# A change to a kernel

A Trainium2 kernel in raw Bass. Each change is traced through the code before it is run; then its result is given, and at the end why.

## The inputs

From the reference program:

~~~python
kernel_name = 'mk_adaln_d1_jaxref_r4_d2d41f'
~~~

The reference program's inputs, by name, type and shape:

~~~text
L0_attn_X: float32 [4, 512, 512]
L0_attn_W_in: float32 [512, 1536]
L0_attn_b_in: float32 [1536]
L0_attn_W_out: float32 [512, 512]
L0_attn_b_out: float32 [512]
L0_attn_gamma: float32 [512]
L0_attn_beta: float32 [512]
L0_ffn_W_up: float32 [512, 512]
L0_ffn_W_down: float32 [512, 512]
L0_ffn_W_gate: float32 [8, 512]
L0_ffn_W_expert: float32 [512, 512]
L0_c: float32 [4, 512]
L0_wmod: float32 [512, 3072]
~~~

## The kernel

This version passes the check below. Parts that the changes do not touch are left out, as marked.

~~~python
import concourse.bass as bass
from concourse import mybir
from contextlib import ExitStack
P = 128
B, S, D = 4, 512, 512
NT = S // P
NC = D // P
ROT = D // 4
NE = 8
NCOMP = 6
EPS = 1e-5
MIN_GATE = 0.25
# ... lines 13 to 15 left out
WK, WV, WQ, WO = range(4)
WUP, WEXP, WDOWN = WK, WV, WQ
KV_BANKS = ((0, 1), (2, 3))
Q_BANKS = (4, 5, 0, 1)
O_BANKS = (2, 3, 4, 5)
U_BANKS = (4, 5)
E_BANKS = (0, 1, 2, 3)
D_BANKS = (4, 5)
T_BANKS = (6, 7)
SMALL_BANK = 7
def build(nc, X, cols, ident, rot, w, wmod, brow, out):
# ... lines 27 to 34 left out
    ROW_CA, ROW_SA, ROW_GA, ROW_GB = range(4)
    mod_rows = nc.dram_tensor("mod_rows", (4, B, D), f32, kind="Internal").ap()
    ctx = ExitStack()
    with ctx:
        def sb(name, shape, dt=f32):
            return ctx.enter_context(nc.sbuf_tensor(name, shape, dt))
        def sem(name):
            return ctx.enter_context(nc.semaphore(name))
        w_hi = sb("w_hi", [P, 4, NC, D], f32r)
        w_lo = sb("w_lo", [P, 4, NC, D], f32r)
        wg_r = sb("wg_r", [P, NC, 2 * NE], f32r)
        stage = sb("stage", [P, 2, NC * D])
        t_hi = sb("t_hi", [P, NC, S], f32r)
        t_lo = sb("t_lo", [P, NC, S], f32r)
        g_hi = sb("g_hi", [P, NC, S], f32r)
        g_lo = sb("g_lo", [P, NC, S], f32r)
        xs = sb("xs", [P, B * NT * D])
        h1 = sb("h1", [P, NT * D])
        z = sb("z", [P, NT, D])
        ca_bc = sb("ca_bc", [P, D])
        sa_bc = sb("sa_bc", [P, D])
        gate_bc = sb("gate_bc", [P, B * D])
        bkv_bc = sb("bkv_bc", [P, 2, D])
        bo_bc = sb("bo_bc", [P, D])
        rot_sb = sb("rot_sb", [P, NT, 2 * ROT])
        kv = sb("kv", [P, 2, 2, D])
        prod = sb("prod", [P, D + 2 * ROT])
        cross = sb("cross", [P, 2 * ROT])
        acc = sb("acc", [P, D + 2 * ROT])
# ... lines 64 to 71 stand in the diff
        ones = sb("ones", [1, P])
        xnm = sb("xnm", [P, NT])
        fold = sb("fold", [P, 2, ROT])
        pair = sb("pair", [P, 2, ROT])
        expo = sb("expo", [P, NT])
        sc = sb("sc", [P, NC * B])
        sc_t = sb("sc_t", [P, 3, NC * B])
        cb_col = sb("cb_col", [P, B * NC])
# ... lines 80 to 84 left out
        hst = sb("hst", [P, NT, 6])
        hmv = sb("hmv", [P, NT, 2])
        hve = sb("hve", [P, NT])
        hrs = sb("hrs", [P, NT])
        hnm = sb("hnm", [P, NT])
        nsq = sb("nsq", [P, 2, 2])
        rnm = sb("rnm", [P, 2, 2])
        wgt = sb("wgt", [P, 2])
# ... lines 93 to 98 stand in the diff
        tdif = sb("tdif", [P, NT, 2])
        tex = sb("tex", [P, NT, 2])
# ... lines 101 to 104 left out
        ps = ctx.enter_context(nc.psum_tensor("ps", [P, 8, 512], f32))
        col_in = sem("col_in")
        const_in = sem("const_in")
        x_in = sem("x_in")
        wm_in = [sem(f"wm_in{i}") for i in range(NCOMP)]
        ca_w = [sem(f"ca_w{k}") for k in range(NC)]
        sa_w = [sem(f"sa_w{k}") for k in range(NC)]
        w_in = [sem(f"w_in{i}") for i in range(7)]
        row_out = sem("row_out")
        ca_in = sem("ca_in")
# ... lines 115 to 117 left out
        cst = sem("cst")
        c_exp = sem("c_exp")
        c_steps = sem("c_steps")
        wg_hi_s = sem("wg_hi_s")
        mod_ps = sem("mod_ps")
# ... lines 123 to 129 stand in the diff
        xnm_s = sem("xnm_s")
        xn_s = sem("xn_s")
        scaled0_s = sem("scaled0_s")
        scaled_s = sem("scaled_s")
        h1_s = sem("h1_s")
        hst_s, hmv_s, hve_s, hrs_s, hnm_s = (sem(n) for n in ("hst_s", "hmv_s", "hve_s", "hrs_s", "hnm_s"))
        z_s = sem("z_s")
        t_ps, t_full, t_his, t_los = (sem(n) for n in ("t_ps", "t_full", "t_his", "t_los"))
# ... lines 138 to 144 left out
        lg_ps, lg_s, top_s, ex_s, rsum_s = (sem(n) for n in ("lg_ps", "lg_s", "top_s", "ex_s", "rsum_s"))
# ... lines 146 to 152 left out
        def wait(eng, s, v):
            if not (isinstance(v, int) and v <= 0):
                eng.wait_ge(s, v)
        def tok(b, t):
            return bass.ds((b * NT + t) * D, D)
        def x_slot(b):
            return xs[:, b * NT * D:(b + 1) * NT * D]
# ... lines 160 to 168 stand in the diff
            for k in range(NC):
                sp.dma_start(x_slot(2)[:, k * D:(k + 1) * D], wmod[1][:, k * D:(k + 1) * D]).then_inc(ca_w[k], 16)
# ... lines 171 to 204 stand in the diff
                             x_batch[bass.ds(b + 1, 1)].rearrange("o p t d -> (o p) t d")).then_inc(x_in, 16)
# ... lines 206 to 217 stand in the diff
                             mod_rows[ROW_GB, b:b + 1, :].to_broadcast([P, D])).then_inc(gb_in, 16)
            with sp.Fori(0, B * NT) as i:
# ... lines 220 to 224 left out
        def _(pool):
            def power(dst, src, n, s):
                nc.gpsimd.tensor_tensor(dst, src, expo[:, 0:n], ALU.pow).then_inc(s, 1)
# ... lines 228 to 237 stand in the diff
                pool.wait_ge(rnm_s, b * NT + t + 1 + FREE_RNM)
                nc.gpsimd.tensor_tensor(wgt[:, t % 2:t % 2 + 1], rnm[:, t % 2, 0:1], rnm[:, t % 2, 1:2],
                                        ALU.mult).then_inc(wgt_s, 1)
            def residual(g, t):
                base = (g * NT + t) * 3
                h = h1[:, t * D:(t + 1) * D]
                pool.wait_ge(z_s, g * NT + t + 1)
                nc.gpsimd.tensor_tensor(h, h, bo_bc[:], ALU.add).then_inc(r_s, 1)
                wait_apart(pool, r_s, base + 1)
                nc.gpsimd.tensor_tensor(h, h, gate_bc[:, bass.ds(g * D, D)], ALU.mult).then_inc(r_s, 1)
                wait_apart(pool, r_s, base + 2)
                nc.gpsimd.tensor_tensor(xs[:, tok(g, t)], xs[:, tok(g, t)], h, ALU.add).then_inc(r_s, 1)
            def attention_out(b, t):
# ... lines 251 to 253 left out
                nc.gpsimd.tensor_tensor(xs[:, tok(b, t)], xs[:, tok(b, t)], tmp[:, t % 2, :], ALU.add).then_inc(x2_s, 1)
            def scale_rows(g, t):
                pool.wait_ge(xn_s, g * NT + t + 1)
                pool.wait_ge(r_s, ((g - 1) * NT + t + 1) * 3)
                if t == 0:
# ... lines 259 to 290 stand in the diff
            def ffn_out(b, t):
                n = b * NT + t
# ... lines 293 to 299 stand in the diff
                ffn_out(B - 1, t)
        @block.scalar
        def _(act):
            def split_hi(i):
                act.wait_ge(w_in[i], 16)
                if i == 4:
# ... lines 306 to 314 stand in the diff
                for i in range(2):
                    act.wait_ge(nsq_s, (b * NT + t) * 2 + i + FREE_NSQ)
                    nc.scalar.activation(sqj[:], kv[:, t % 2, i, :], ACT.Square,
                                         accum_out=nsq[:, t % 2, i:i + 1]).then_inc(nsq_s, 1)
            def normalise_x(g):
                act.wait_ge(xnm_s, g + 1)
                wait(act, t_ps, g * NC)
# ... lines 322 to 331 stand in the diff
            def t_evac(g, c, ffn, after_q=False):
                n = g * NC + c
                act.wait_ge(t_ps, n + 1)
                if after_q and c < 2:
                    act.wait_ge(q_los, n - 1)
                else:
                    wait(act, t_los, n - 1)
                if ffn:
                    j = bass.ds((g - B) * NC + c, 1)
                    scale, bias = cb_col[:, j], sb_col[:, j]
                else:
                    scale, bias = col[:, COL_GAMMA + c:COL_GAMMA + c + 1], col[:, COL_BETA + c:COL_BETA + c + 1]
                nc.scalar.activation(full[:, c % 2, :], ps[:, T_BANKS[c % 2], :], ACT.Identity,
                                     bias=bias, scale=scale).then_inc(t_full, 1)
                act.wait_ge(t_full, n + 1)
                nc.scalar.activation(t_hi[:, c, :], full[:, c % 2, :], ACT.Copy).then_inc(t_his, 1)
            def q_evac(b, c):
                n = b * NC + c
                act.wait_ge(q_ps, n + 1)
                if c == 0:
                    act.wait_ge(ab_sb, b + 1)
                if c >= 2:
                    act.wait_ge(q_los, n - 1)
                else:
                    act.wait_ge(t_los, n + 3)
                nc.scalar.activation(full[:, c % 2, :], ps[:, Q_BANKS[c], :], ACT.Identity,
                                     bias=ab_col[:, c:c + 1], scale=a_col[:, c:c + 1]).then_inc(q_full, 1)
                act.wait_ge(q_full, n + 1)
                nc.scalar.activation(g_hi[:, c, :], full[:, c % 2, :], ACT.Copy).then_inc(q_his, 1)
            def u_evac(b, c):
                act.wait_ge(u_ps, b * NC + c + 1)
                nc.scalar.activation(g_hi[:, c, :], ps[:, U_BANKS[c % 2], :], ACT.Relu).then_inc(u_his, 1)
            def e_evac(b, t):
# ... lines 365 to 368 left out
                nc.scalar.activation(es[:, t % 2, :], ps[:, E_BANKS[t], :], ACT.Copy,
                                     scale=rsum[:, t:t + 1]).then_inc(es_s, 1)
            def attention(b, last):
                for t in range(NT):
                    norm_sums(b, t)
                    if t == 2 and not last:
# ... lines 375 to 388 stand in the diff
                    t_evac(b + 1, c, last, after_q=True)
            state = {"first": True}
# ... lines 391 to 394 left out
            act.sem_inc(nsq_s, FREE_NSQ)
            act.wait_ge(col_in, 16)
# ... lines 397 to 411 stand in the diff
            with act.Fori(0, B - 1) as b:
                attention(b, False)
# ... lines 414 to 425 stand in the diff
                            act.wait_ge(e_ps, b * NT + NT)
                        t_evac(b + B + 1, c, True)
# ... lines 428 to 437 left out
        def _(dve):
            v = nc.vector
            def split_lo(i):
# ... lines 441 to 449 stand in the diff
                for t in range(NT):
                    v.bn_stats(xst[:, t, :], xs[:, tok(g, t)]).then_inc(xst_s, 1)
# ... lines 452 to 454 left out
                dve.wait_ge(xmv_s, g * NT + NT)
                v.tensor_scalar(xve[:], xmv[:, :, 1], EPS, None, ALU.add).then_inc(xve_s, 1)
# ... lines 457 to 489 stand in the diff
                                ALU.subtract).then_inc(t_los, 1)
            def kv_rows(b, t):
                n = b * NT + t
                pair = KV_BANKS[t % 2]
                dve.wait_ge(kv_ps, n + 1)
                dve.wait_ge(nsq_s, (n - 1) * 2 + FREE_NSQ)
                v.tensor_tensor(kv[:, t % 2], ps[:, pair[0]:pair[0] + 2, :], bkv_bc[:], ALU.add).then_inc(kv_sb, 1)
            def kv_products(b, t):
                n = b * NT + t
                k, val = kv[:, t % 2, 0, :], kv[:, t % 2, 1, :]
                dve.wait_ge(kv_sb, n + 1)
                v.tensor_tensor(cross[:, 0:ROT], k[:, 0:ROT], val[:, ROT:2 * ROT], ALU.mult).then_inc(kcross, 1)
                v.tensor_tensor(cross[:, ROT:2 * ROT], k[:, ROT:2 * ROT], val[:, 0:ROT], ALU.mult).then_inc(kcross, 1)
                dve.wait_ge(kacc, n + FREE_ACC)
                v.tensor_tensor(prod[:, 0:D], k, val, ALU.mult).then_inc(kprod, 1)
                dve.wait_ge(kcross, n * 2 + 2)
                v.tensor_tensor(prod[:, D + ROT:D + 2 * ROT], cross[:, 0:ROT], cross[:, ROT:2 * ROT],
                                ALU.add).then_inc(krot, 1)
                dve.wait_ge(kprod, n + 1)
                v.tensor_tensor(prod[:, D:D + ROT], prod[:, 0:ROT], prod[:, ROT:2 * ROT], ALU.subtract).then_inc(krot, 1)
                dve.wait_ge(krot, n * 3 + 2)
                v.tensor_tensor(prod[:, D:D + 2 * ROT], prod[:, D:D + 2 * ROT], rot_sb[:, t, :],
                                ALU.mult).then_inc(krot, 1)
# ... lines 513 to 522 left out
            def a_pairs(b):
# ... lines 524 to 527 left out
                v.tensor_tensor(pair[:, 0, :], fold[:, 0, :], fold[:, 1, :], ALU.add).then_inc(afold, 1)
                v.tensor_tensor(pair[:, 1, :], fold[:, 0, :], fold[:, 1, :], ALU.subtract).then_inc(afold, 1)
            def a_evac(b):
                dve.wait_ge(a_ps, b + 1)
                v.tensor_scalar(a_col[:], ps[:, SMALL_BANK, 0:NC], 1.0 - IDENTITY_WEIGHT, IDENTITY_WEIGHT,
                                ALU.mult, ALU.add).then_inc(a_sb, 1)
                dve.wait_ge(a_sb, b + 1)
                v.tensor_tensor(ab_col[:], a_col[:], col[:, COL_BQ:COL_BQ + NC], ALU.mult).then_inc(ab_sb, 1)
            def q_split(b, c):
                dve.wait_ge(q_his, b * NC + c + 1)
                v.tensor_tensor(g_lo[:, c, :], full[:, c % 2, :], g_hi[:, c, :].bitcast(f32),
                                ALU.subtract).then_inc(q_los, 1)
            def o_evac(b, t):
# ... lines 541 to 544 left out
                v.tensor_tensor(tmp[:, t % 2, :], ps[:, O_BANKS[t], :], gate_bc[:, bass.ds(b * D, D)],
                                ALU.mult).then_inc(o_y, 1)
            def attention(b, last):
                for t in range(NT):
# ... lines 549 to 552 left out
                    if t == 0 and not last:
                        x_stats(b + 1)
# ... lines 555 to 590 stand in the diff
                dve.wait_ge(mod_sb, done + 2)
                v.scalar_tensor_tensor(g, g, -1.0, g, ALU.mult, ALU.max).then_inc(mod_sb, 1)
                dve.wait_ge(mod_sb, done + 3)
                v.tensor_scalar(g, g, MIN_GATE, None, ALU.max).then_inc(mod_sb, 1)
                dve.wait_ge(mod_sb, done + 4)
                v.scalar_tensor_tensor(g, sign, -1.0, g, ALU.add, ALU.mult).then_inc(mod_sb, 1)
            for s, n in ((kacc, FREE_ACC), (o_y, FREE_O), (d_y, FREE_DY)):
                dve.sem_inc(s, n)
            v.memset(half[:, 0:1], 1.0).then_inc(cst, 1)
            v.memset(half[:, 1:2], 0.5).then_inc(cst, 1)
            v.memset(ones[:], 1.0).then_inc(cst, 1)
            v.memset(expo[:], -0.5).then_inc(cst, 1)
            dve.wait_ge(c_exp, 1)
            v.tensor_scalar(sc_t[:, 1, :], sc_t[:, 0, :], 1.0, None, ALU.add).then_inc(c_steps, 1)
# ... lines 605 to 607 left out
            v.tensor_tensor(sc[:], sc_t[:, 2, :], col[:, COL_C:COL_C + NC * B], ALU.mult).then_inc(c_steps, 1)
            dve.wait_ge(wg_hi_s, 1)
# ... lines 610 to 649 stand in the diff
                wait_apart(dve, lg_s, b * 2 + 2)
                for t in range(NT):
                    v.max(top8[:, t, :], lg[:, t, :]).then_inc(top_s, 1)
                dve.wait_ge(top_s, b * 5 + 4)
                v.tensor_tensor(tdif[:], top8[:, :, 0:2], top8[:, :, 0:1].to_broadcast([P, NT, 2]),
                                ALU.subtract).then_inc(top_s, 1)
            def routing_sum(b):
                dve.wait_ge(ex_s, b + 1)
                v.tensor_tensor(tsum[:], tex[:, :, 0], tex[:, :, 1], ALU.add).then_inc(lg_sum, 1)
# ... lines 659 to 661 left out
                v.tensor_tensor(trw[:], tex[:], trec[:].rearrange("p (t o) -> p t o", o=1).to_broadcast([P, NT, 2]),
                                ALU.mult).then_inc(lg_sum, 1)
                dve.wait_ge(lg_sum, b * 3 + 3)
                v.tensor_tensor(rsum[:], trw[:, :, 0], trw[:, :, 1], ALU.add).then_inc(rsum_s, 1)
            def u_split(b, c):
                dve.wait_ge(u_his, b * NC + c + 1)
                v.scalar_tensor_tensor(g_lo[:, c, :], ps[:, U_BANKS[c % 2], :], 0.0, g_hi[:, c, :].bitcast(f32),
                                       ALU.max, ALU.subtract).then_inc(u_los, 1)
            def d_evac(b, t, last):
                n = b * NT + t
                y = tmp[:, t % 2, :]
# ... lines 673 to 676 left out
                v.tensor_tensor(y, ps[:, D_BANKS[t % 2], :], es[:, t % 2, :], ALU.add).then_inc(d_y, 1)
# ... lines 678 to 693 stand in the diff
                        t_split(b + B + 1, c)
# ... lines 695 to 703 left out
        def _(pe):
            mm = nc.tensor.matmul
            def three(dst, l_hi, l_lo, r_hi, r_lo, start, stop):
                mm(dst, l_hi, r_hi, start=start, stop=False)
                mm(dst, l_hi, r_lo, start=False, stop=False)
                return mm(dst, l_lo, r_hi, start=False, stop=stop)
            def mod_row(bank, src, sems):
                for k in range(NC):
                    pe.wait_ge(sems[k % len(sems)], 16)
                    last = mm(ps[0:B, bank, :], sc[:, k * B:(k + 1) * B], src[:, k * D:(k + 1) * D],
                              start=(k == 0), stop=(k == NC - 1))
                last.then_inc(mod_ps, 1)
            def mod_col(bank, src, s):
                pe.wait_ge(s, 16)
                for c in range(NC):
                    for k in range(NC):
                        last = mm(ps[:, bank, c * B:(c + 1) * B], src[:, k * D + c * P:k * D + (c + 1) * P],
                                  sc[:, k * B:(k + 1) * B], start=(k == 0), stop=(k == NC - 1))
                last.then_inc(mod_ps, 1)
            def transposes(g, c):
                if c == 0:
                    pe.wait_ge(z_s, g * NT + NT)
                wait(pe, t_full, g * NC + c - 1)
                for t in range(NT):
                    last = nc.tensor.transpose(ps[:, T_BANKS[c % 2], t * P:(t + 1) * P], z[:, t, c * P:(c + 1) * P], idn[:])
                last.then_inc(t_ps, 1)
            def kv_tile(b, t):
                if t == 1:
# ... lines 732 to 743 stand in the diff
                for k in range(NC):
                    last = three(ps[:, bank, :], w_hi[:, r, k, c * P:(c + 1) * P], w_lo[:, r, k, c * P:(c + 1) * P],
                                 t_hi[:, k, :], t_lo[:, k, :], k == 0, k == NC - 1)
                last.then_inc(s, 1)
            def a_sums(b):
                pe.wait_ge(afold, b * 3 + 3)
                a = ps[:, SMALL_BANK, :]
                mm(a[:, 0:1], pair[:, 0, :], half[:, 1:2], start=True, stop=True)
                mm(a[:, 1:2], pair[:, 1, :], half[:, 1:2], start=True, stop=True)
                mm(a[:, 2:3], acc[:, 2 * P:3 * P], half[:, 0:1], start=True, stop=True)
                mm(a[:, 3:4], acc[:, 3 * P:4 * P], half[:, 0:1], start=True, stop=True).then_inc(a_ps, 1)
            def attention(b, last):
                for t in range(NT):
                    kv_tile(b, t)
                for c in range(NC):
# ... lines 759 to 762 left out
                    if c == 0:
                        pe.wait_ge(wlo, 1)
# ... lines 765 to 767 left out
                for c in range(NC):
                    pe.wait_ge(q_los, b * NC + c + 1)
                    for t in range(NT):
                        if c == 0 and t == 0:
                            pe.wait_ge(kv_sb, b * NT + NT)
                            pe.wait_ge(wlo, 2)
                        if c == 0 and t == 3:
                            pe.wait_ge(q_los, b * NC + 2)
                        done = three(ps[:, O_BANKS[t], :], g_hi[:, c, t * P:(t + 1) * P], g_lo[:, c, t * P:(t + 1) * P],
# ... lines 777 to 787 stand in the diff
            for i in range(2):
# ... lines 789 to 801 stand in the diff
                attention(b, False)
# ... lines 803 to 814 stand in the diff
                    if c < 2:
                        pe.wait_ge(o_y, B * NT - 1 + c + FREE_O)
                        pe.wait_ge(d_y, (b * NT + c - 2) * 2 + 1 + FREE_DY)
# ... lines 818 to 823 stand in the diff
                        done = three(ps[:, E_BANKS[t], :], t_hi[:, k, t * P:(t + 1) * P], t_lo[:, k, t * P:(t + 1) * P],
                                     w_hi[:, WEXP, k, :], w_lo[:, WEXP, k, :], k == 0, k == NC - 1)
                    done.then_inc(e_ps, 1)
# ... lines 827 to 830 left out
                for t in range(NT):
                    if t < 2:
                        pe.wait_ge(u_los, b * NC + NC)
                        pe.wait_ge(wlo, 5)
                    else:
                        pe.wait_ge(d_y, (b * NT + t - 2) * 2 + 1 + FREE_DY)
                    for k in range(NC):
                        done = three(ps[:, D_BANKS[t % 2], :], g_hi[:, k, t * P:(t + 1) * P], g_lo[:, k, t * P:(t + 1) * P],
                                     w_hi[:, WDOWN, k, :], w_lo[:, WDOWN, k, :], k == 0, k == NC - 1)
                    done.then_inc(d_ps, 1)
# ... lines 841 to 846 left out
def layout(inputs):
# ... lines 848 to 853 left out
    w_in = a["L0_attn_W_in"].reshape(D, 3, D)[:, :, perm]
# ... lines 855 to 857 left out
    wmod = a["L0_wmod"].reshape(D, NCOMP, D)
# ... lines 859 to 863 left out
    rot = np.concatenate([np.cos(2 * ang), -np.sin(2 * ang)], axis=1).astype(np.float32)
# ... lines 865 to 885 left out
~~~

## The check

Each version is built for the chip and then run in the instruction-level simulator with its race detector on. The run must end, and the outputs must be finite and agree with the reference within bounds. A version can fail by a data race, a semaphore race, a deadlock, NaN or inf, wrong values, a read of memory that it has not written, or a refusal by the build. The simulator fills memory that was never written with NaN and refuses most reads of bytes that still belong to an earlier tile. The race detector takes semaphore waits and drains, with what follows from them, as order. Queue order serves between TensorE's matmuls and transposes, except in the row-tile case below; on another engine it does not order a compute instruction's write after an earlier compute instruction's read, whatever the distance. It also counts as data races, when nothing orders them, two engines on one PSUM bank and 32-partition quadrant, reads included; two matmuls from different row tiles of one tiling mode into one bank and quadrant; and two Pool instructions in which different Q7 cores both read or both write the same 16 partitions, the cores being counted from each operand's start partition. A wait on an engine's compute instruction covers its earlier compute instructions. Most reads of SBUF or PSUM bytes last written under another tensor's name are refused, padding included.

## Change 1, to the kernel above

~~~diff
--- before.py
+++ after.py
@@ -64,8 +64,9 @@
         full = sb("full", [P, 2, S])
         tmp = sb("tmp", [P, 2, D])
         es = kv[:, :, 0, :]
-        rows = kv[0:B].rearrange("b i j d -> b (i j) d")
-        sign = gate_bc[0:B, 0:2 * D].rearrange("b (i d) -> b i d", i=2)
+        rows = kv[0:B, :, 0, :]
+        gate_rows = tmp[0:B]
+        sign = kv[0:B, :, 1, :]
         col = sb("col", [P, COLS])
         idn = sb("idn", [P, P])
         half = sb("half", [P, 2])
@@ -93,6 +94,7 @@
         sqj = sb("sqj", [P, D], mybir.dt.bfloat16)
         a_col = sb("a_col", [P, NC])
         ab_col = sb("ab_col", [P, NC])
+        lgt = sb("lgt", [2 * NE, S])
         lg2 = sb("lg2", [P, NT, 2 * NE])
         lg = sb("lg", [P, NT, NE])
         top8 = sb("top8", [P, NT, 8])
@@ -123,7 +125,11 @@
         mod_sb = sem("mod_sb")
         whi = sem("whi")
         wlo = sem("wlo")
-        wlo_kv = sem("wlo_kv")
+        wlo_k, wlo_v = sem("wlo_k"), sem("wlo_v")
+        ident_in = sem("ident_in")
+        gate_out = sem("gate_out")
+        lg_t = sem("lg_t")
+        lg_ps2 = sem("lg_ps2")
         bc_ps, bc_s = sem("bc_ps"), sem("bc_s")
         afold = sem("afold")
         xst_s, xmv_s, xve_s, xrs_s = (sem(n) for n in ("xst_s", "xmv_s", "xve_s", "xrs_s"))
@@ -160,9 +166,9 @@
         def wait_apart(eng, s, v):
             eng.wait_ge(s, v)
             eng.sem_inc(waits_done, 1)
-        N_CONST = 4 * 16
+        N_CONST = 3 * 16
         W_ORDER = (WK, WV, WQ, WO, WUP, WEXP, WDOWN)
-        W_SLOT = (0, 1, 0, 1, 0, 1, 0)
+        w_raw = (stage[:, 0, :], stage[:, 1, :], x_slot(1), stage[:, 0, :], stage[:, 1, :], stage[:, 0, :], stage[:, 1, :])
         @block.sync
         def _(sp):
             sp.dma_start(col[:], cols).then_inc(col_in, 16)
@@ -171,34 +177,37 @@
             sp.dma_start(x_slot(0).rearrange("p (t d) -> p t d", t=NT), x_batch[0]).then_inc(x_in, 16)
             for k in range(NC):
                 sp.dma_start(x_slot(3)[:, k * D:(k + 1) * D], wmod[0][:, k * D:(k + 1) * D]).then_inc(sa_w[k], 16)
-            sp.dma_start(stage[:, 0, :], w[0]).then_inc(w_in[0], 16)
-            sp.dma_start(stage[:, 1, :], w[1]).then_inc(w_in[1], 16)
-            sp.dma_start(idn[:], ident).then_inc(const_in, 16)
             sp.dma_start(x_slot(1), wmod[2]).then_inc(wm_in[2], 16)
+            sp.dma_start(gate_bc[:], wmod[4]).then_inc(wm_in[4], 16)
+            sp.dma_start(idn[:], ident).then_inc(ident_in, 16)
             sp.wait_ge(mod_ps, 1)
             sp.dma_start(x_slot(2), wmod[5]).then_inc(wm_in[5], 16)
             sp.wait_ge(mod_ps, 2)
-            sp.dma_start(x_slot(3), wmod[4]).then_inc(wm_in[4], 16)
-            sp.wait_ge(mod_ps, 3)
-            sp.dma_start(x_slot(1), wmod[3]).then_inc(wm_in[3], 16)
-            sp.dma_start(rot_sb[:], rot).then_inc(const_in, 16)
-            sp.dma_start(bkv_bc[:].rearrange("p a d -> p (a d)"), brow[0:1, 0:2 * D].to_broadcast([P, 2 * D])).then_inc(const_in, 16)
-            sp.dma_start(bo_bc[:], brow[0:1, 2 * D:3 * D].to_broadcast([P, D])).then_inc(const_in, 16)
-            sp.wait_ge(wlo_kv, 1)
-            sp.dma_start(stage[:, 0, :], w[2]).then_inc(w_in[2], 16)
+            sp.dma_start(x_slot(3), wmod[3]).then_inc(wm_in[3], 16)
+            sp.dma_start(w_raw[0], w[0]).then_inc(w_in[0], 16)
+            sp.dma_start(w_raw[1], w[1]).then_inc(w_in[1], 16)
             sp.wait_ge(mod_sb, 2)
             sp.dma_start(mod_rows[ROW_CA], rows[:, 0, :]).then_inc(row_out, 16)
             sp.dma_start(mod_rows[ROW_SA], rows[:, 1, :]).then_inc(row_out, 16)
-            sp.wait_ge(wlo_kv, 2)
-            sp.dma_start(stage[:, 1, :], w[3]).then_inc(w_in[3], 16)
-            sp.wait_ge(mod_sb, 7)
-            sp.dma_start(mod_rows[ROW_GA], rows[:, 2, :]).then_inc(row_out, 16)
-            sp.dma_start(mod_rows[ROW_GB], rows[:, 3, :]).then_inc(row_out, 16)
-            sp.wait_ge(row_out, 64)
+            sp.dma_start(bkv_bc[:].rearrange("p a d -> p (a d)"), brow[0:1, 0:2 * D].to_broadcast([P, 2 * D])).then_inc(const_in, 16)
+            sp.dma_start(rot_sb[:], rot).then_inc(const_in, 16)
+            sp.dma_start(bo_bc[:], brow[0:1, 2 * D:3 * D].to_broadcast([P, D])).then_inc(const_in, 16)
+            sp.wait_ge(mod_ps, 3)
+            sp.dma_start(w_raw[2], w[2]).then_inc(w_in[2], 16)
+            sp.wait_ge(mod_sb, 8)
+            sp.dma_start(mod_rows[ROW_GA], gate_rows[:, 0, :]).then_inc(gate_out, 16)
+            sp.dma_start(mod_rows[ROW_GB], gate_rows[:, 1, :]).then_inc(gate_out, 16)
+            sp.wait_ge(gate_out, 32)
             for b in range(B):
                 sp.dma_start(gate_bc[:, b * D:(b + 1) * D],
                              mod_rows[ROW_GA, b:b + 1, :].to_broadcast([P, D])).then_inc(ga_in, 16)
+            sp.wait_ge(row_out, 32)
+            sp.wait_ge(wlo_k, NC)
+            sp.dma_start(w_raw[3], w[3]).then_inc(w_in[3], 16)
+            sp.wait_ge(wlo_v, NC)
+            sp.dma_start(w_raw[4], w[4]).then_inc(w_in[4], 16)
             sp.wait_ge(mod_ps, 6)
+            sp.wait_ge(wlo, 1)
             with sp.Fori(0, B - 1) as b:
                 sp.wait_ge(x_in, b * 16 + 16)
                 sp.dma_start(xs[:, bass.ds((b + 1) * NT * D, NT * D)].rearrange("p (t d) -> p t d", t=NT),
@@ -206,12 +215,10 @@
                 sp.wait_ge(h1_s, b * NT + NT)
                 sp.dma_start(ca_bc[:], mod_rows[ROW_CA, bass.ds(b + 1, 1), :].to_broadcast([P, D])).then_inc(ca_in, 16)
                 sp.dma_start(sa_bc[:], mod_rows[ROW_SA, bass.ds(b + 1, 1), :].to_broadcast([P, D])).then_inc(ca_in, 16)
-            sp.wait_ge(wlo, 1)
-            sp.dma_start(stage[:, 0, :], w[4]).then_inc(w_in[4], 16)
             sp.wait_ge(wlo, 2)
-            sp.dma_start(stage[:, 1, :], w[5]).then_inc(w_in[5], 16)
+            sp.dma_start(w_raw[5], w[5]).then_inc(w_in[5], 16)
             sp.wait_ge(wlo, 3)
-            sp.dma_start(stage[:, 0, :], w[6]).then_inc(w_in[6], 16)
+            sp.dma_start(w_raw[6], w[6]).then_inc(w_in[6], 16)
             sp.wait_ge(o_y, B * NT + FREE_O)
             for b in range(B):
                 sp.dma_start(gate_bc[:, b * D:(b + 1) * D],
@@ -228,10 +235,13 @@
             def rstd_x(g):
                 pool.wait_ge(xve_s, g + 1)
                 power(xrs[:], xve[:], NT, xrs_s)
-            def rstd_h(g):
-                pool.wait_ge(hve_s, g + 1)
+            def rstd_h(g, t0, n):
+                pool.wait_ge(hve_s, g * NT + t0 + n)
                 wait(pool, z_s, g * NT)
-                power(hrs[:], hve[:], NT, hrs_s)
+                nc.gpsimd.tensor_tensor(hrs[:, t0:t0 + n], hve[:, t0:t0 + n], expo[:, 0:n], ALU.pow).then_inc(hrs_s, n)
+            def low_k(k):
+                nc.gpsimd.tensor_tensor(w_lo[:, WK, k, :], w_raw[0][:, k * D:(k + 1) * D],
+                                        w_hi[:, WK, k, :].bitcast(f32), ALU.subtract).then_inc(wlo_k, 1)
             def weight(b, t):
                 pool.wait_ge(nsq_s, (b * NT + t) * 2 + 2 + FREE_NSQ)
                 power(rnm[:, t % 2, :], nsq[:, t % 2, :], 2, rnm_s)
@@ -259,32 +269,35 @@
                     pool.wait_ge(ca_in, g * 32)
                 nc.gpsimd.tensor_tensor(h1[:, t * D:(t + 1) * D], z[:, t, :], ca_bc[:], ALU.mult).then_inc(scaled_s, 1)
             def attention(b, last):
-                for t in range(NT):
-                    weight(b, t)
-                    if t == 1:
-                        rstd_h(b + 1) if last else rstd_x(b + 1)
-                    if t == 3 and not last:
-                        scale_rows(b + 1, 0)
-                        scale_rows(b + 1, 1)
-                    residual(b, t)
+                weight(b, 0)
+                residual(b, 1)
+                weight(b, 1)
+                rstd_h(b + 1, 0, NT) if last else rstd_x(b + 1)
+                residual(b, 2)
+                weight(b, 2)
                 if not last:
-                    scale_rows(b + 1, 2)
+                    for t in range(3):
+                        scale_rows(b + 1, t)
+                weight(b, 3)
+                residual(b, 3)
+                if not last:
                     scale_rows(b + 1, 3)
-                    rstd_h(b + 1)
+                    rstd_h(b + 1, 0, 2)
+                    rstd_h(b + 1, 2, 2)
+                    residual(b + 1, 0)
                 for t in range(NT):
                     attention_out(b, t)
             pool.sem_inc(rnm_s, FREE_RNM)
-            for i in range(2):
-                pool.wait_ge(whi, i + 1)
-                nc.gpsimd.tensor_tensor(w_lo[:, W_ORDER[i]].rearrange("p k n -> p (k n)"), stage[:, W_SLOT[i], :],
-                                        w_hi[:, W_ORDER[i]].rearrange("p k n -> p (k n)").bitcast(f32),
-                                        ALU.subtract).then_inc(wlo_kv, 1)
-                if i == 0:
-                    pool.wait_ge(cst, 4)
-                    rstd_x(0)
-            rstd_h(0)
+            pool.wait_ge(cst, 4)
+            rstd_x(0)
+            rstd_h(0, 0, 2)
+            rstd_h(0, 2, 2)
+            pool.wait_ge(whi, 1)
+            for k in range(NC):
+                low_k(k)
             pool.wait_ge(ga_in, B * 16)
             pool.wait_ge(const_in, N_CONST)
+            residual(0, 0)
             with pool.Fori(0, B - 1) as b:
                 attention(b, False)
             attention(B - 1, True)
@@ -293,7 +306,7 @@
                 wait_apart(pool, d_y, n * 2 + 2 + FREE_DY)
                 nc.gpsimd.tensor_tensor(xs[:, tok(b, t)], xs[:, tok(b, t)], tmp[:, t % 2, :], ALU.add).then_inc(out_s, 1)
             with pool.Fori(0, B - 1) as b:
-                rstd_h(b + B + 1)
+                rstd_h(b + B + 1, 0, NT)
                 for t in range(NT):
                     ffn_out(b, t)
             for t in range(NT):
@@ -306,9 +319,7 @@
                     act.wait_ge(kv_ps, B * NT)
                 if i == 6:
                     act.wait_ge(q_ps, B * NC)
-                slot = W_SLOT[i]
-                nc.scalar.activation(w_hi[:, W_ORDER[i]].rearrange("p k n -> p (k n)"), stage[:, slot, :],
-                                     ACT.Copy).then_inc(whi, 1)
+                nc.scalar.activation(w_hi[:, W_ORDER[i]].rearrange("p k n -> p (k n)"), w_raw[i], ACT.Copy).then_inc(whi, 1)
             def norm_sums(b, t):
                 act.wait_ge(kv_sb, b * NT + t + 1)
                 act.wait_ge(rnm_s, b * NT + t - 1 + FREE_RNM)
@@ -322,10 +333,11 @@
                 for t in range(NT):
                     nc.scalar.activation(z[:, t, :], xs[:, tok(g, t)], ACT.Identity, bias=xnm[:, t:t + 1],
                                          scale=xrs[:, t:t + 1]).then_inc(xn_s, 1)
-            def normalise(g):
-                act.wait_ge(hnm_s, g + 1)
-                wait(act, t_ps, g * NC)
-                for t in range(NT):
+            def normalise(g, t0, n):
+                act.wait_ge(hnm_s, g * NT + t0 + n)
+                if t0 == 0:
+                    wait(act, t_ps, g * NC)
+                for t in range(t0, t0 + n):
                     src = h1[:, t * D:(t + 1) * D] if first_ln(g) else xs[:, tok(g_off(g), t)]
                     nc.scalar.activation(z[:, t, :], src, ACT.Identity, bias=hnm[:, t:t + 1],
                                          scale=hrs[:, t:t + 1]).then_inc(z_s, 1)
@@ -375,14 +387,14 @@
                         normalise_x(b + 1)
                 state["first"] = not last
                 if last:
-                    normalise(b + 1)
-                for c in range(NC):
-                    q_evac(b, c)
-                if last:
                     split_hi(4)
                     split_hi(5)
-                else:
-                    normalise(b + 1)
+                    normalise(b + 1, 0, NT)
+                for c in range(NC):
+                    q_evac(b, c)
+                if not last:
+                    normalise(b + 1, 0, 2)
+                    normalise(b + 1, 2, 2)
                 for c in range(NC):
                     if c == 0:
                         act.wait_ge(q_ps, b * NC + NC)
@@ -397,15 +409,16 @@
             nc.scalar.activation(sc_t[:, 0, :], col[:, COL_C:COL_C + NC * B], ACT.Exp, scale=-1.0).then_inc(c_exp, 1)
             nc.scalar.activation(wg_r[:, :, 0:NE], col[:, COL_WG:COLS].rearrange("p (k e) -> p k e", k=NC),
                                  ACT.Copy).then_inc(wg_hi_s, 1)
-            split_hi(0)
             normalise_x(0)
             for i, dst in enumerate((ca_bc, sa_bc)):
                 act.wait_ge(bc_ps, i + 1)
                 nc.scalar.activation(dst[:], ps[:, 2 + i, :], ACT.Copy).then_inc(bc_s, 1)
-            split_hi(1)
-            normalise(0)
+            normalise(0, 0, 2)
+            normalise(0, 2, 2)
+            split_hi(0)
             for c in range(NC):
                 t_evac(0, c, False)
+            split_hi(1)
             split_hi(2)
             split_hi(3)
             act.wait_ge(mod_sb, 9)
@@ -414,12 +427,15 @@
             attention(B - 1, True)
             split_hi(6)
             def ffn(b, last):
-                act.wait_ge(top_s, b * 5 + 5)
-                nc.scalar.activation(tex[:], tdif[:], ACT.Exp).then_inc(ex_s, 1)
+                act.wait_ge(lg_ps, b + 1)
+                nc.scalar.activation(lgt[:], ps[0:2 * NE, SMALL_BANK, :], ACT.Copy).then_inc(lg_t, 1)
                 for c in range(NC):
                     u_evac(b, c)
+                    if c == 1:
+                        act.wait_ge(top_s, b * 5 + 5)
+                        nc.scalar.activation(tex[:], tdif[:], ACT.Exp).then_inc(ex_s, 1)
                 if not last:
-                    normalise(b + B + 1)
+                    normalise(b + B + 1, 0, NT)
                 for c in range(NC):
                     if not last:
                         if c == 0:
@@ -441,9 +457,8 @@
                 dve.wait_ge(whi, i + 1)
                 if i == 4:
                     dve.wait_ge(kv_ps, B * NT)
-                slot = W_SLOT[i]
                 r = W_ORDER[i]
-                v.tensor_tensor(w_lo[:, r].rearrange("p k n -> p (k n)"), stage[:, slot, :],
+                v.tensor_tensor(w_lo[:, r].rearrange("p k n -> p (k n)"), w_raw[i],
                                 w_hi[:, r].rearrange("p k n -> p (k n)").bitcast(f32), ALU.subtract).then_inc(wlo, 1)
             def x_stats(g):
                 dve.wait_ge(x_in, g * 16 + 16)
@@ -457,33 +472,31 @@
             def x_shift(g):
                 dve.wait_ge(xrs_s, g + 1)
                 v.scalar_tensor_tensor(xnm[:], xmv[:, :, 0], -1.0, xrs[:], ALU.mult, ALU.mult).then_inc(xnm_s, 1)
-            def h_rows(g, t0):
-                n = g * NT
-                if t0 == 0:
-                    wait(dve, ca_in, g * 32)
-                for t in (t0, t0 + 1):
-                    h = h1[:, t * D:(t + 1) * D]
-                    if isinstance(g, int):
-                        dve.wait_ge(scaled0_s, t + 1)
-                    else:
-                        dve.wait_ge(scaled_s, n + t + 1 - NT)
-                    v.tensor_tensor(h, h, sa_bc[:], ALU.add).then_inc(h1_s, 1)
-                for t in (t0, t0 + 1):
-                    dve.wait_ge(h1_s, n + t + 1)
-                    v.bn_stats(hst[:, t, :], h1[:, t * D:(t + 1) * D]).then_inc(hst_s, 1)
+            def h_row(g, t):
+                n = g * NT + t
+                h = h1[:, t * D:(t + 1) * D]
+                if isinstance(g, int):
+                    dve.wait_ge(scaled0_s, t + 1)
+                else:
+                    dve.wait_ge(scaled_s, n + 1 - NT)
+                v.tensor_tensor(h, h, sa_bc[:], ALU.add).then_inc(h1_s, 1)
+            def h_stats(g, t):
+                dve.wait_ge(h1_s, g * NT + t + 1)
+                v.bn_stats(hst[:, t, :], h1[:, t * D:(t + 1) * D]).then_inc(hst_s, 1)
             def x2_rows(g, t):
                 if t == 0:
                     wait_apart(dve, x2_s, (g - B + 1) * NT)
                 v.bn_stats(hst[:, t, :], xs[:, tok(g - B, t)]).then_inc(hst_s, 1)
-            def h_aggr(g):
-                for t in range(NT):
+            def h_aggr(g, t0, n):
+                for t in range(t0, t0 + n):
                     wait_apart(dve, hst_s, g * NT + t + 1)
                     v.bn_aggr(hmv[:, t, :], hst[:, t, :]).then_inc(hmv_s, 1)
-                dve.wait_ge(hmv_s, g * NT + NT)
-                v.tensor_scalar(hve[:], hmv[:, :, 1], EPS, None, ALU.add).then_inc(hve_s, 1)
-            def h_shift(g):
-                dve.wait_ge(hrs_s, g + 1)
-                v.scalar_tensor_tensor(hnm[:], hmv[:, :, 0], -1.0, hrs[:], ALU.mult, ALU.mult).then_inc(hnm_s, 1)
+                dve.wait_ge(hmv_s, g * NT + t0 + n)
+                v.tensor_scalar(hve[:, t0:t0 + n], hmv[:, t0:t0 + n, 1], EPS, None, ALU.add).then_inc(hve_s, n)
+            def h_shift(g, t0, n):
+                dve.wait_ge(hrs_s, g * NT + t0 + n)
+                v.scalar_tensor_tensor(hnm[:, t0:t0 + n], hmv[:, t0:t0 + n, 0], -1.0, hrs[:, t0:t0 + n],
+                                       ALU.mult, ALU.mult).then_inc(hnm_s, n)
             def t_split(g, c):
                 dve.wait_ge(t_his, g * NC + c + 1)
                 v.tensor_tensor(t_lo[:, c, :], full[:, c % 2, :], t_hi[:, c, :].bitcast(f32),
@@ -555,36 +568,46 @@
                     elif t == 0:
                         for j in range(NT):
                             x2_rows(B, j)
-                        h_aggr(B)
+                        h_aggr(B, 0, NT)
+                    elif t == 1 and not last:
+                        x_shift(b + 1)
                     elif t == 1:
-                        if last:
-                            h_shift(B)
-                        else:
-                            x_shift(b + 1)
+                        h_shift(B, 0, NT)
                 kv_sum(b, NT - 1)
                 a_pairs(b)
-                a_evac(b)
-                q_split(b, 0)
-                if not last:
-                    h_rows(b + 1, 0)
-                q_split(b, 1)
-                if not last:
-                    h_rows(b + 1, 2)
-                q_split(b, 2)
-                if not last:
-                    h_aggr(b + 1)
-                q_split(b, 3)
-                if not last:
-                    h_shift(b + 1)
                 if last:
                     split_lo(4)
+                    a_evac(b)
+                    q_split(b, 0)
+                    q_split(b, 1)
                     split_lo(5)
+                    q_split(b, 2)
+                    q_split(b, 3)
+                else:
+                    dve.wait_ge(ca_in, b * 32 + 32)
+                    h_row(b + 1, 0)
+                    h_row(b + 1, 1)
+                    a_evac(b)
+                    h_stats(b + 1, 0)
+                    h_stats(b + 1, 1)
+                    q_split(b, 0)
+                    h_aggr(b + 1, 0, 2)
+                    h_row(b + 1, 2)
+                    q_split(b, 1)
+                    h_shift(b + 1, 0, 2)
+                    h_row(b + 1, 3)
+                    h_stats(b + 1, 2)
+                    q_split(b, 2)
+                    h_stats(b + 1, 3)
+                    h_aggr(b + 1, 2, 2)
+                    q_split(b, 3)
+                    h_shift(b + 1, 2, 2)
                 for c in range(NC):
                     t_split(b + 1, c)
                 for t in range(NT):
                     o_evac(b, t)
-            def gate_rows(done):
-                g = rows[:, 2:4, :]
+            def guard_gates(done):
+                g = gate_rows
                 v.tensor_copy(g, ps[0:B, 4:6, :]).then_inc(mod_sb, 1)
                 dve.wait_ge(mod_sb, done + 1)
                 v.tensor_scalar(sign, g, 0.0, 2.0, ALU.is_ge, ALU.mult).then_inc(mod_sb, 1)
@@ -610,40 +633,50 @@
             v.tensor_tensor(wg_r[:, :, NE:2 * NE], col[:, COL_WG:COLS].rearrange("p (k e) -> p k e", k=NC),
                             wg_r[:, :, 0:NE].bitcast(f32), ALU.subtract).then_inc(c_steps, 1)
             x_stats(0)
-            x_shift(0)
             dve.wait_ge(mod_ps, 1)
             v.tensor_scalar(rows[:, 0, :], ps[0:B, 0, :], 1.0, None, ALU.add).then_inc(mod_sb, 1)
+            x_shift(0)
             dve.wait_ge(mod_ps, 2)
             v.tensor_copy(rows[:, 1, :], ps[0:B, 1, :]).then_inc(mod_sb, 1)
-            dve.wait_ge(bc_s, 1)
-            for t in range(NT):
-                dve.wait_ge(xn_s, t + 1)
-                v.tensor_tensor(h1[:, t * D:(t + 1) * D], z[:, t, :], ca_bc[:], ALU.mult).then_inc(scaled0_s, 1)
-            dve.wait_ge(bc_s, 2)
-            h_rows(0, 0)
-            h_rows(0, 2)
-            h_aggr(0)
-            h_shift(0)
+            for t0 in (0, 2):
+                for t in (t0, t0 + 1):
+                    dve.wait_ge(bc_s, 1)
+                    dve.wait_ge(xn_s, t + 1)
+                    v.tensor_tensor(h1[:, t * D:(t + 1) * D], z[:, t, :], ca_bc[:], ALU.mult).then_inc(scaled0_s, 1)
+                dve.wait_ge(bc_s, 2)
+                for t in (t0, t0 + 1):
+                    h_row(0, t)
+                for t in (t0, t0 + 1):
+                    h_stats(0, t)
+                h_aggr(0, t0, 2)
+                if t0 == 2:
+                    h_shift(0, 2, 2)
+                else:
+                    h_shift(0, 0, 2)
             dve.wait_ge(mod_ps, 4)
-            gate_rows(2)
+            v.tensor_scalar(cb_col[:].rearrange("p (b c) -> p c b", c=NC),
+                            ps[:, 0, 0:NC * B].rearrange("p (c b) -> p c b", c=NC), 1.0, None, ALU.add).then_inc(mod_sb, 1)
             for c in range(NC):
                 t_split(0, c)
             dve.wait_ge(mod_ps, 5)
-            v.tensor_scalar(cb_col[:].rearrange("p (b c) -> p c b", c=NC),
-                            ps[:, 0, 0:NC * B].rearrange("p (c b) -> p c b", c=NC), 1.0, None, ALU.add).then_inc(mod_sb, 1)
+            guard_gates(3)
             dve.wait_ge(mod_ps, 6)
             v.tensor_copy(sb_col[:].rearrange("p (b c) -> p c b", c=NC),
                           ps[:, 1, 0:NC * B].rearrange("p (c b) -> p c b", c=NC)).then_inc(mod_sb, 1)
+            dve.wait_ge(whi, 2)
+            for k in range(NC):
+                v.tensor_tensor(w_lo[:, WV, k, :], w_raw[1][:, k * D:(k + 1) * D],
+                                w_hi[:, WV, k, :].bitcast(f32), ALU.subtract).then_inc(wlo_v, 1)
             split_lo(2)
             split_lo(3)
             dve.wait_ge(const_in, N_CONST)
-            dve.wait_ge(row_out, 64)
+            dve.wait_ge(row_out, 32)
             with dve.Fori(0, B - 1) as b:
                 attention(b, False)
             attention(B - 1, True)
             split_lo(6)
             def routing(b):
-                dve.wait_ge(lg_ps, b + 1)
+                dve.wait_ge(lg_ps2, b + 1)
                 v.tensor_copy(lg2[:], ps[:, SMALL_BANK, 0:NT * 2 * NE].rearrange("p (t e) -> p t e", t=NT)).then_inc(lg_s, 1)
                 dve.wait_ge(lg_s, b * 2 + 1)
                 v.tensor_tensor(lg[:], lg2[:, :, 0:NE], lg2[:, :, NE:2 * NE], ALU.add).then_inc(lg_s, 1)
@@ -678,16 +711,17 @@
                 dve.wait_ge(d_y, n * 2 + 1 + FREE_DY)
                 v.tensor_tensor(y, y, gate_bc[:, bass.ds(b * D, D)], ALU.mult).then_inc(d_y, 1)
             def ffn(b, last):
-                routing(b)
                 for c in range(NC):
                     u_split(b, c)
+                    if c == 0:
+                        routing(b)
                     if not last:
                         x2_rows(b + B + 1, c)
-                    if c == 0:
+                    if c == 1:
                         routing_sum(b)
                 if not last:
-                    h_aggr(b + B + 1)
-                    h_shift(b + B + 1)
+                    h_aggr(b + B + 1, 0, NT)
+                    h_shift(b + B + 1, 0, NT)
                 dve.wait_ge(gb_in, B * 16)
                 for c in range(NC):
                     if not last:
@@ -732,12 +766,14 @@
                     pe.wait_ge(o_y, (b - 1) * NT + 2 + FREE_O)
                 if t >= 2:
                     pe.wait_ge(kv_sb, b * NT + t - 1)
-                pair = KV_BANKS[t % 2]
+                banks = KV_BANKS[t % 2]
                 for k in range(NC):
                     if t == 0:
                         pe.wait_ge(t_los, b * NC + k + 1)
                     lo, hi = t_lo[:, k, t * P:(t + 1) * P], t_hi[:, k, t * P:(t + 1) * P]
-                    for bank, r in zip(pair, (WK, WV)):
+                    for bank, r, split in zip(banks, (WK, WV), (wlo_k, wlo_v)):
+                        if t == 0:
+                            pe.wait_ge(split, k + 1)
                         last = three(ps[:, bank, :], hi, lo, w_hi[:, r, k, :], w_lo[:, r, k, :], k == 0, k == NC - 1)
                 last.then_inc(kv_ps, 1)
             def feature_chunk(bank, r, c, s):
@@ -777,11 +813,17 @@
                                      w_hi[:, WO, c, :], w_lo[:, WO, c, :], c == 0, c == NC - 1)
                         if c == NC - 1:
                             done.then_inc(o_ps, 1)
-                    if c == 1:
+                    if last:
+                        if c == 0:
+                            transposes(b + 1, 0)
+                        if c < NC - 1:
+                            transposes(b + 1, c + 1)
+                    elif c == 2:
                         transposes(b + 1, 0)
                         transposes(b + 1, 1)
-                    elif c > 1:
-                        transposes(b + 1, c)
+                    elif c == 3:
+                        transposes(b + 1, 2)
+                        transposes(b + 1, 3)
             pe.wait_ge(c_steps, 3)
             mod_row(0, x_slot(2), ca_w)
             mod_row(1, x_slot(3), sa_w)
@@ -789,13 +831,12 @@
                 pe.wait_ge(mod_sb, i + 1)
                 mm(ps[:, 2 + i, :], ones[:], rows[0:1, i, :], start=True, stop=True).then_inc(bc_ps, 1)
             mod_row(4, x_slot(1), wm_in[2:3])
+            mod_col(0, gate_bc[:], wm_in[4])
             mod_row(5, x_slot(2), wm_in[5:6])
-            mod_col(0, x_slot(3), wm_in[4])
-            pe.wait_ge(const_in, N_CONST)
+            pe.wait_ge(ident_in, 16)
             for c in range(NC):
                 transposes(0, c)
-            mod_col(1, x_slot(1), wm_in[3])
-            pe.wait_ge(wlo_kv, 2)
+            mod_col(1, x_slot(3), wm_in[3])
             pe.wait_ge(bc_s, 2)
             pe.wait_ge(mod_sb, 9)
             with pe.Fori(0, B - 1) as b:
@@ -803,12 +844,9 @@
             attention(B - 1, True)
             def ffn(b, last):
                 pe.wait_ge(t_los, (b + B) * NC + NC)
-                for t in range(NT):
-                    dst = ps[:, SMALL_BANK, t * 2 * NE:(t + 1) * 2 * NE]
-                    for k in range(NC):
-                        mm(dst, t_hi[:, k, t * P:(t + 1) * P], wg_r[:, k, :], start=(k == 0), stop=False)
-                        done = mm(dst[:, 0:NE], t_lo[:, k, t * P:(t + 1) * P], wg_r[:, k, 0:NE],
-                                  start=False, stop=(k == NC - 1))
+                for k in range(NC):
+                    mm(ps[0:2 * NE, SMALL_BANK, :], wg_r[:, k, :], t_hi[:, k, :], start=(k == 0), stop=False)
+                    done = mm(ps[0:NE, SMALL_BANK, :], wg_r[:, k, 0:NE], t_lo[:, k, :], start=False, stop=(k == NC - 1))
                 done.then_inc(lg_ps, 1)
                 pe.wait_ge(wlo, 3)
                 for c in range(NC):
@@ -818,6 +856,12 @@
                     else:
                         pe.wait_ge(u_los, b * NC + c - 1)
                     feature_chunk(U_BANKS[c % 2], WUP, c, u_ps)
+                    if c == 0:
+                        wait_apart(pe, lg_t, b + 1)
+                        for t in range(NT):
+                            done = nc.tensor.transpose(ps[:, SMALL_BANK, t * 2 * NE:(t + 1) * 2 * NE],
+                                                       lgt[:, t * P:(t + 1) * P], idn[0:2 * NE, 0:2 * NE])
+                        done.then_inc(lg_ps2, 1)
                 pe.wait_ge(wlo, 4)
                 for t in range(NT):
                     for k in range(NC):
~~~

### Trace

1. Hunks in order.
- Aliases: `rows` becomes `kv[0:B, :, 0, :]`, `sign` becomes `kv[0:B, :, 1, :]`, `gate_rows` becomes `tmp[0:B]`.
- Adds `lgt` [16, 512] and semaphores `wlo_k`, `wlo_v`, `ident_in`, `gate_out`, `lg_t`, `lg_ps2`; drops `wlo_kv`.
- `N_CONST` 48; `w_raw` puts w[2] in `x_slot(1)`, the rest in `stage`.
- SP: reordered loads, `gate_bc` as staging for wmod[4].
- Pool: `rstd_h` in halves, `low_k`, residuals and `scale_rows` reordered.
- ACT: `normalise` in halves, splits moved, `lgt` copy.
- DVE: `h_row`/`h_stats`/`h_aggr`/`h_shift` in parts, `guard_gates`, WV split, `routing` moved.
- PE: kv waits per k, transposes moved, logits transposed through bank 7.

2. Do the prologue counts agree? PE's `mod_ps`: rows into banks 0, 1, 4 give 1, 2, 3; `mod_col(0, gate_bc[:])` 4; bank 5 row 5; `mod_col(1, x_slot(3))` 6. DVE takes `cb_col` at 4, `guard_gates(3)` at 5, `sb_col` at 6. `mod_sb`: rows 1, 2; `cb_col` 3; guard 4 to 8, each wait `done + 1` to `done + 4` naming its predecessor; `sb_col` 9. SP's `mod_sb` 8 is the finished gates. Counts match.

3. Are staging buffers overwritten too early?
- wmod[5] into `x_slot(2)` follows `mod_ps` 1, wmod[3] into `x_slot(3)` follows 2, w[2] into `x_slot(1)` follows 3: each the matmul that read the slot.
- `gate_bc` gets broadcast gates after `mod_sb` 8, hence after `mod_ps` 5, past its read at 4.
- Batch 1 enters `x_slot(1)` after `wlo` 1; `split_lo(2)` had waited `whi` 3, so both readers are done.
- Stage 0: w[3] after `wlo_k` 4, w[5] after `wlo` 2. Stage 1: w[4] after `wlo_v` 4, w[6] after `wlo` 3. Every lo split has waited for its hi split.

4. Do the aliases collide? Row DMAs read kv [0,0] and [1,0]; `sign` writes [0,1] and [1,1]: disjoint. The first `kv_rows` waits `kv_ps`, and PE waited `mod_sb` 9, which orders the sign reads and the bc matmul reads; DVE also waits `row_out` 32 for the two DMAs. For `tmp`, SP waits `gate_out` 32 before the broadcasts, Pool waits `ga_in` before its first `weight`, and `o_evac` comes after sums that use that weight. The `tmp` reads are therefore finished.

5. Constants: bkv, rot and bo add 48 to `const_in`, matching `N_CONST`; PE needs only `idn`, covered by `ident_in` 16. `mod_rows` reads of CA/SA follow `row_out` 32, of GA/GB `gate_out` 32.

6. Prologue cycle? ACT: `normalise_x(0)`, bc copies, two halves of `normalise`, `split_hi(0)`, t_evac, splits 1, 2, 3. `split_hi(3)` needs w[3], which needs `mod_sb` 8 and `wlo_k` 4. Guard needs `t_split(0,·)` and `mod_ps` 5; `low_k` needs `whi` 1. Neither needs ACT beyond t_evac. The `wlo_v` split needs `whi` 2 and `mod_ps` 6, whose transposes need only t_evac. It drains.

7. LN halves, g = 0: `h_aggr(0,0,2)` raises `hve_s` to 2, `rstd_h` waits 0+0+2, `hrs_s` 2, `hnm_s` 2, `normalise(0,0,2)` waits 2. Second half: 4 throughout. ACT writes z[0:2] while DVE still reads z[2:4]: different bytes. Trip g = 2: halves wait 10 and 12. g = B = 4 uses n = 4, reaching 20. The Trainium skill says compute semaphores step by 1, while the code already uses other amounts in `sem_inc`; the counting holds with steps of n.

Same-engine overwrite of `hmv` by the next group: DVE has meanwhile waited `t_his`, downstream of `hnm_s`. `hrs` rewriting waits `z_s` g·NT. Ordered.

8. Pool order, b = 0. `r_s`: `residual(0,0)` 3, then residuals 1, 2 give 9. `scale_rows(1,0..2)` wait 3, 6, 9: met. They need `xn_s` 5 to 7, from ACT's `normalise_x(1)` after `norm_sums(0,2)`, itself needing `x_shift(1)` after Pool's `rstd_x(1)`, already issued. None needs `weight(0,3)`, still behind. `scale_rows(1,3)` waits 12, after `residual(0,3)`.

Then `residual(1,0)` waits `z_s` 5: ACT gives it after q_evac and DVE's `h_shift(1,0,2)`, with `rstd_h(1,0,2)` already issued. `rstd_h(1,2,2)` waits for `h_aggr(1,2,2)`, between q_splits that need only ACT. Its base is 12, and trip b = 1 continues at 15. The last attention omits the next residual, and the count ends at 48. There is no cycle.

9. h1 and `sa_bc`: `h_row(b+1,t)` waits `scaled_s` b·4+t+1; DVE waits `ca_in` (b+1)·32; SP refills only after `h1_s` of the whole earlier group. `residual(b+1,0)` overwrites h1 row 0 after `z_s`, past both its stats and normalise reads.

10. Last attention: ACT does `split_hi(4)`, `split_hi(5)` and normalise before q_evac; w[5] needs `wlo` 2, old by then. DVE does `split_lo(4)` before `a_evac`, needing only `whi` 5 and `kv_ps` 16. PE transposes 0 and 1 after O chunk 0; transpose 2 after chunk 1 needs `t_full` 17, for which t_evac needs `q_los` 15 from DVE, not from PE. Transpose 3 needs `t_full` 18, likewise. Bank 7's `a_evac` precedes the `q_los` that PE waited for.

11. kv tile: at t = 0 each k waits `wlo_k`/`wlo_v` k+1; later tiles follow on the same PE queue. w_hi is covered by the split that waited on `whi`.

12. New logits: stationary [128,16], moving [128,512], one whole 2 KiB bank on partitions 0–15; the second matmul adds on rows 0–7. The first has start at k = 0, so bits are set by one opener. Rows 0–7 hold hi terms, 8–15 the lo-weight terms. After transpose, columns 0–7 and 8–15 are what `routing` adds. Operands [16,128] and `idn[0:16,0:16]` fit a transpose to [128,16].

Bank 7: ACT reads after `lg_ps`, PE transposes after `lg_t`, DVE reads after `lg_ps2`. The next group's transposes into bank 7 wait `z_s`, downstream of `h_shift`, which DVE runs after routing. `lgt` is rewritten after the next `lg_ps`, later on PE than its reading transposes.

13. FFN cycle? DVE: `u_split(0)`, routing, `u_split(1)`, `routing_sum`. ACT: copy, u_evac 0, 1, then exp on `top_s` 5, then u_evac 2. PE chunk 1 does not wait `u_los`. DVE reaches routing after `u_his` 1, so exp gets its input and `routing_sum` its `ex_s`. No loop.

14. Space: the printed large tensors come to roughly 209 KiB before and `lgt` adds 2 KiB, against 224 KiB active; the 208 KiB figure was already passed by the earlier version, and an exact total cannot be formed from the printed lines.

15. Weighing: no printed access is left unordered and no count disagrees. The riskiest new access is the reuse of bank 7 between logits, ACT copy, transposes and routing, closed by `wait_apart(pe, lg_t, b + 1)` and `dve.wait_ge(lg_ps2, b + 1)`. Left-out lines, such as those opening `o_evac`, remain a residual risk. The forecast is a pass.

Verdict before the run: it passes the check (chance of passing: 82 in 100).

### Result

The version passed the check.

## Why change 1 passed

A near version failed with a data race:

~~~text
PsumBankConflict: PSUM bank conflict (core 0): PE WRITE(ps) and the earlier Activation READ(ps) both use PSUM bank 6, partitions 0-31, and nothing orders them: the earlier instruction is Activation instruction #147 and engine PE is only synchronized with Activation instructions through #145.
Prior Instruction I-822 : ACT Activation wait:S[t_los]>=17 out=[dt.float32@full_set:[[1024, 128], [1, 512]]] in=[dt.float32@ps_set+3072:[[4096, 128], [1, 512]], dt.float32@sb_col_set+2:[[16, 128], [1, 1]], dt.float32@cb_col_set+2:[[16, 128], [1, 1]], 0] func=ActivationFunctionType.Identity  update:S[t_full]++1
[cut]
~~~

From that version to this one:

~~~diff
--- before.py
+++ after.py
@@ -814,8 +814,9 @@
                         if c == NC - 1:
                             done.then_inc(o_ps, 1)
-                    if last and c < 3:
+                    if last:
                         if c == 0:
                             transposes(b + 1, 0)
-                        transposes(b + 1, c + 1)
+                        if c < NC - 1:
+                            transposes(b + 1, c + 1)
                     elif c == 2:
                         transposes(b + 1, 0)
~~~

The easiest place to break was PE's bank reuse in the last attention. `if last:` now claims all four values of `c`, and `if c < NC - 1:` issues nothing at `c` 3. PE so issues `transposes(4, 0)` to `transposes(4, 3)` once each; chunk 2 waits `t_full` 17 and chunk 3 waits 18, each the count made by the evacuation of the bank being reused.

The near version tested `if last and c < 3:`. At `c` 3 the last trip fell through to `elif c == 3`, which issued `transposes(b + 1, 2)` and `transposes(b + 1, 3)` a second time. The repeated chunk 2 waits only `t_full` 17, long met. The message names Activation's read of bank 6 (`ps_set+3072`, `sb_col_set+2`, wait `t_los` 17), which is `t_evac(4, 2)`. Its `t_full` increment makes 19, and no transpose of group 4 waits for that. PE was synchronized through #145, likely the evacuation of chunk 1, and the read is #147. The PE write is not identified; likely it is the repeated chunk 2.

The rule is the checker's, in the message, and the PSUM page has it: two engines on one bank and quadrant need order.

On a chip. No chip run of this version is shown, and a pass in the simulator leaves that open.

The trace in hindsight. The forecast was right. Step 10 decided the place the near run broke: it lists each last-trip transpose once, with `t_full` 17 and 18 recounted correctly. It tested them for a cycle, and bank 7 only against `a_evac`; it did not test whether a transpose could overwrite a bank before its `t_evac`, and did not say that `c` 3 issues none.

Step 6 is false where it says "whose transposes need only t_evac": PE also waits `ident_in` 16 and `z_s` 4. Those come from SP and from earlier ACT work, so the drain still holds.

Step 14 rests on a partial total, and step 15 leaves `o_evac`'s hidden opening open; the pass settles both for the checker. The trace named no fault.

To carry over. When a loop gains a branch for its last trip beside an `elif` chain, run every index through the chain and check that each PSUM-writing call is issued exactly once, since a repeated call's semaphore wait is already met.
